# A change to a kernel

A Trainium2 kernel in raw Bass. Each change is traced through the code before it is run; then its result is given, and at the end why.

## The inputs

The reference program's inputs, by name, type and shape:

~~~text
x: float32 [128, 32, 128]
ctx_1024: float32 [128, 257, 128]
mask_BxS2_bk0: bool [128, 257]
mask_Bx1x1xS2_if1: int32 [128, 1, 1, 257]
L0_xattn_g1: float32 [128]
L0_xattn_b1: float32 [128]
L0_xattn_g2: float32 [128]
L0_xattn_b2: float32 [128]
L0_xattn_Wq: float32 [128, 1024]
L0_xattn_Wkv: float32 [128, 2048]
L0_xattn_Wout: float32 [1024, 128]
L0_attn_W_in: float32 [128, 128]
L0_attn_b_in: float32 [128]
L0_attn_W_gate: float32 [128, 128]
L0_attn_b_gate: float32 [128]
L0_attn_forget_lambda: float32 [128]
L0_ffn_w_gate: float32 [384, 128]
L0_ffn_w_up: float32 [384, 128]
L0_ffn_w_down: float32 [128, 384]
L1_xattn_W_q: float32 [128, 128]
L1_xattn_b_q: float32 [128]
L1_xattn_W_k: float32 [128, 128]
L1_xattn_b_k: float32 [128]
L1_xattn_W_v: float32 [128, 128]
L1_xattn_b_v: float32 [128]
L1_xattn_W_o: float32 [128, 128]
L1_xattn_b_o: float32 [128]
L1_attn_W_qkv: float32 [128, 384]
L1_attn_b_qkv: float32 [384]
L1_attn_W_proj: float32 [128, 128]
L1_attn_b_proj: float32 [128]
L1_ffn_gate_w: float32 [16, 128]
L1_ffn_w_gate_up: float32 [16, 128, 128]
L1_ffn_w_down: float32 [16, 64, 128]
L1_ffn_shared_w_gate: float32 [352, 128]
L1_ffn_shared_w_up: float32 [352, 128]
L1_ffn_shared_w_down: float32 [128, 352]
L1_ffn_shared_gate_w: float32 [1, 128]
~~~

## The kernel

This version passes the check below. Parts that the changes do not touch are left out, as marked.

~~~python
from contextlib import ExitStack
import numpy as np
import concourse.bass as bass
from concourse import mybir
F32 = mybir.dt.float32
BF16 = mybir.dt.bfloat16
F32R = mybir.dt.float32r
U8 = mybir.dt.uint8
I32 = mybir.dt.int32
ALU = mybir.AluOpType
ACT = mybir.ActivationFunctionType
AX = mybir.AxisListType
ABSMAX = bass.bass_isa.ReduceOp.absmax
ds = bass.ds
P = 128
B, L, D = 128, 32, 128
N_CTX = 257
# ... lines 18 to 21 left out
CHUNKS = TOK // CH
# ... lines 23 to 140 left out
def setup(k, io):
    nc = k.nc
    keep = k.keep
    sb = lambda name, shape, dt=F32: keep.enter_context(nc.sbuf_tensor(name, shape, dt))
# ... lines 145 to 175 left out
    with ExitStack() as stack:
# ... lines 177 to 195 left out
        stats_ready = k.sem("x_stats_ready")
# ... lines 197 to 368 left out
def xattn0_inputs(k, io, stack):
# ... lines 370 to 372 left out
    with ExitStack() as st:
# ... lines 374 to 384 left out
        with nc.Block() as block:
# ... lines 386 to 429 left out
            def _(act):
                act.sem_inc(copied, 2)
                with act.Fori(0, CHUNKS // 2) as g:
                    c = g * 2
                    for u in range(2):
                        act.wait_ge(turned, c + (u + 3))
                        nc.scalar.activation(k.latT[:, ds((c + u) * CH, CH)], bank[u][:], ACT.Identity, bias=k.b2c,
                                             scale=k.g2c).then_inc(copied, 1)
# ... lines 438 to 450 left out
def xattn0(k, io):
    nc = k.nc
    with ExitStack() as stack:
        xattn0_inputs(k, io, stack)
        sb = lambda name, shape, dt=F32: stack.enter_context(nc.sbuf_tensor(name, shape, dt))
        psum = lambda name: stack.enter_context(nc.psum_tensor(name, [P, CH], F32))
        sem = k.sem
# ... lines 458 to 465 left out
        bias = sb("a_bias", [P, 8, KEYS0])
# ... lines 467 to 489 left out
        x_stats_ready = sem("a_x_stats_ready")
# ... lines 491 to 498 left out
        with nc.Block() as block:
# ... lines 500 to 531 left out
            def _(pool):
# ... lines 533 to 536 left out
                nc.gpsimd.memset(bias[:, :, 2 * P:2 * P + L], 0.0).then_inc(zeroed, 1)
                spread = lambda a: a[:].unsqueeze(1).broadcast_to([P, 2, D])
                def step(g, j):
# ... lines 540 to 552 left out
                    if b == 3 and live(g, j, 8):
# ... lines 554 to 564 left out
                        nc.gpsimd.tensor_scalar(bias[:, slots, 0:2 * P], kept[:, u, :, 0:2 * P], NEG0, -NEG0, ALU.mult, ALU.add)
                        nc.gpsimd.tensor_scalar(bias[:, slots, KEYS0 - 1:KEYS0], kept[:, u, :, 2 * P:N_CTX], NEG0, -NEG0,
# ... lines 567 to 569 left out
            def _(dve):
                def mask(g, j, grp):
# ... lines 572 to 575 left out
                    nc.vector.tensor_tensor_reduce(
                        out=neg[:, grp, :], in0=score_ps[grp % 2][:, 0:KEYS0], in1=bias[:, n, :], scale=-DH0 ** -0.5,
                        scalar=3.4e38, op0=ALU.add, op1=ALU.min, accum_out=nmax[:, par, grp:grp + 1]).then_inc(masked, 1)
                def step(g, j):
# ... lines 580 to 632 left out
                    if b == 0 and live(g, j, -1):
                        wait_apart(k, dve, x_added, t)
                        tile_stats(k, t - 1).then_inc(x_stats_ready, 1)
                dve.wait_ge(zeroed, 1)
                run_steps(dve, step, LEAD, LAG)
                dve.wait_ge(x_stats_ready, TILES)
            @block.scalar
            def _(act):
                def exp(g, j, grp):
                    s, par = g * 8 + j, (j + 1) % 2
                    act.wait_ge(masked, s * 4 + (5 + grp))
                    nc.scalar.activation(prob[:, par, grp, :], neg[:, grp, :], ACT.Exp, bias=nmax[:, par, grp:grp + 1],
                                         scale=-1.0, accum_out=rsum[:, par, grp:grp + 1]).then_inc(exped, 1)
                def normalise(g, j, grp):
                    part = prob[:, (j + 1) % 2, grp, 0:2 * P]
                    return nc.scalar.activation(part, part, ACT.Copy, scale=rinv[:, (j + 1) % 2, grp:grp + 1])
# ... lines 649 to 703 left out
                        wait(pe, probT_ready[2], s)
                    for grp in range(GROUPS):
                        last = nc.tensor.transpose(turn_ps[kt][:, grp * P:(grp + 1) * P],
                                                   prob[:, j % 2, grp, kt * P:(kt + 1) * P], k.ident[:])
                    last.then_inc(turned[kt], 1)
                def turn_tails(g, j):
                    pe.wait_ge(tail_prob_ready, g * 8 + j + 1)
                    wait_apart(k, pe, probT_ready[0], g * 8 + j + 1)
                    for i in range(2):
                        last = nc.tensor.transpose(turn_ps[0][:, i * P:(i + 1) * P], prob_tail[:, j % 2, i].rearrange("p f n -> p (f n)"), k.ident[:])
                    last.then_inc(turned[2], 1)
                def values(g, j, kt):
                    s = g * 8 + j
                    pe.wait_ge(probT_ready[kt], s + 1)
                    if kt == 0:
                        wait(pe, oT_ready, s)
                    for half in range(2):
                        nc.tensor.matmul(out_ps[:, half, 0:2 * P], xn[:, j, kt, :], probT[:, kt, half * 2 * P:(half + 1) * 2 * P],
                                         start=(kt == 0), stop=False)
                def tail_values(g, j):
                    s = g * 8 + j
                    pe.wait_ge(probT_ready[2], s + 1)
                    if j % 4 == 0:
                        pe.wait_ge(tail_loaded[j // 4], (g + 1) * 64)
                    for half in range(2):
                        rows = slice(half * HALF, (half + 1) * HALF)
                        last = nc.tensor.matmul(out_ps[:, half, 0:2 * P], tail[rows, j, :], probT[rows, 2, 0:2 * P], start=False, stop=True)
                    last.then_inc(out_ready, 1)
                def query(g, j):
                    ahead, hg = quarter(j % 4)
                    t = tile_of(g, j)
                    wait(pe, q_copied, (t + ahead) * 4 + hg)
                    for h in range(4):
                        last = nc.tensor.matmul(q_ps[:, h * P:(h + 1) * P], k.A[:, 4 * hg + h, :],
                                                k.latT[:, ds((t + ahead) * P, P)], start=True, stop=True)
                    last.then_inc(q_ready, 1)
                def step(g, j):
                    s, t, u, b = g * 8 + j, tile_of(g, j), j // 4, j % 4
                    here, ahead = live(g, j, 0), live(g, j, 1)
                    if ahead:
                        score(g, j, 0)
                        score(g, j, 1)
                    if here:
                        turn(g, j, 0)
                        turn(g, j, 1)
                    if ahead:
                        score(g, j, 2)
                        score(g, j, 3)
                    if live(g, j, 4 * quarter(b)[0] - b):
                        query(g, j)
                    if b == 0 and live(g, j, -1):
                        pe.wait_ge(oT_ready, s)
                        wait(pe, xnT_ready, s + 3 if live(g, j, 2) else B)
                        for h in range(H):
                            last = nc.tensor.matmul(proj_ps, oT[:, h, :], k.U[:, h, :], start=(h == 0), stop=(h == H - 1))
                        last.then_inc(proj_ready, 1)
                    if here:
                        values(g, j, 0)
                        turn_tails(g, j)
                    if live(g, j, 3):
                        n = (j + 3) % 8
                        pe.wait_ge(xn_ready, s + 4)
                        wait(pe, xnT_ready, s + 3)
                        if b == 0:
                            wait(pe, x_added, t)
                        for kt in range(2):
                            last = nc.tensor.transpose(ctx_ps[:, kt * P:(kt + 1) * P], xn[:, n, kt, :], k.ident[:])
                        last.then_inc(ctx_turned, 1)
                    if here:
                        values(g, j, 1)
                        tail_values(g, j)
                run_steps(pe, step, LEAD, LAG)
    k.xattn0_weights.close()
def rglru0(k, io):
    nc = k.nc
    with ExitStack() as stack:
        sb = lambda name, shape: stack.enter_context(nc.sbuf_tensor(name, shape, F32))
        psum = lambda name: stack.enter_context(nc.psum_tensor(name, [P, CH], F32))
        sem = k.sem
        yT = sb("r_yT", [P, TOK])
# ... lines 784 to 789 stand in the diff
        gates_done, gates_read, chain = sem("r_gates_done"), sem("r_gates_read"), sem("r_softplus_chain")
        with nc.Block() as block:
            @block.tensor
            def _(pe):
                with pe.Fori(0, CHUNKS // 2) as g:
                    c = g * 2
                    for u in range(2):
                        pe.wait_ge(gates_read, c + (u + 1))
                        y = yT[:, ds((c + u) * CH, CH)]
                        nc.tensor.matmul(in_ps[u][:], k.w_in[:], y, start=True, stop=True)
                        nc.tensor.matmul(rec_ps[u][:], k.w_gate[:], y, start=True, stop=True).then_inc(gates_done, 1)
            @block.scalar
            def _(act):
                act.wait_ge(chain, 1)
                nc.scalar.activation(sp_[:, 1:2], sp_[:, 0:1], ACT.Exp, scale=-1.0).then_inc(chain, 1)
                act.sem_inc(gates_read, 2)
                def gates(c):
                    for u in range(2):
                        act.wait_ge(gates_done, c + (u + 1))
                        cols = ds((c + u) * CH, CH)
                        nc.scalar.activation(gate_in[:, cols], in_ps[u][:], ACT.Sigmoid, bias=k.b_in)
                        nc.scalar.activation(alpha[:, cols], rec_ps[u][:], ACT.Sigmoid, bias=k.b_gate).then_inc(gates_read, 1)
                gates(0)
                with act.Fori(1, CHUNKS // 2) as g:
                    gates(g * 2)
                act.wait_ge(gates_read, CHUNKS + 2)
                act.wait_ge(chain, 17)
                nc.scalar.activation(alpha[:], alpha[:], ACT.Exp, scale=sp_[:, 5:6]).then_inc(gates_read, 1)
                act.wait_ge(gates_read, CHUNKS + 3)
            @block.vector
            def _(dve):
                size, e, q, q2, t, rate = (sp_[:, j:j + 1] for j in range(6))
                nc.vector.scalar_tensor_tensor(size, k.lam, -1.0, k.lam, ALU.mult, ALU.max).then_inc(chain, 1)
                dve.wait_ge(chain, 2)
                nc.vector.tensor_scalar(q, e, 2.0, None, ALU.add).then_inc(chain, 1)
                dve.wait_ge(chain, 3)
                nc.vector.reciprocal(q, q).then_inc(chain, 1)
                dve.wait_ge(chain, 4)
                nc.vector.tensor_tensor(q, q, e, ALU.mult).then_inc(chain, 1)
                dve.wait_ge(chain, 5)
                nc.vector.tensor_tensor(q2, q, q, ALU.mult).then_inc(chain, 1)
                dve.wait_ge(chain, 6)
                nc.vector.tensor_scalar(t, q2, 1.0 / 17, None, ALU.mult).then_inc(chain, 1)
                for n, odd in enumerate((15, 13, 11, 9, 7, 5, 3)):
                    dve.wait_ge(chain, 7 + n)
                    nc.vector.scalar_tensor_tensor(t, t, 1.0 / odd, q2, ALU.add, ALU.mult).then_inc(chain, 1)
                dve.wait_ge(chain, 14)
                nc.vector.scalar_tensor_tensor(t, t, 1.0, q, ALU.add, ALU.mult).then_inc(chain, 1)
                nc.vector.tensor_scalar(q2, k.lam, 0.0, -8.0, ALU.max, ALU.mult).then_inc(chain, 1)
                dve.wait_ge(chain, 16)
                nc.vector.scalar_tensor_tensor(rate, t, -16.0, q2, ALU.mult, ALU.add).then_inc(chain, 1)
# ... lines 841 to 850 stand in the diff
                    for u in range(2):
                        a = alpha[:, ds((c + u) * CH, CH)]
                        pool.wait_ge(rooted, c + (u + 1))
                        nc.gpsimd.tensor_tensor(square[:, u], a, a, ALU.mult).then_inc(squared, 1)
                        pool.wait_ge(scanned, c + (u + 1))
                        nc.gpsimd.tensor_tensor(drive[:, u], gate_in[:, ds((c + u) * CH, CH)], yT[:, ds((c + u) * CH, CH)], ALU.mult)\
# ... lines 857 to 876 stand in the diff
                    dve.wait_ge(drive_ready, c + (u + 1))
                    nc.vector.tensor_tensor(drive[:, u], drive[:, u], beta[:, u], ALU.mult).then_inc(half_driven, 1)
                    dve.wait_ge(half_driven, c + (u + 1))
                    dve.wait_ge(cleared, c + (u + 1))
                    dve.wait_ge(turned, c + (u + 1))
                    nc.vector.tensor_tensor_scan(h[:, u], alpha[:, cols], drive[:, u], 0.0, ALU.mult, ALU.add)\
                        .then_inc(scanned, 1)
                def add(g, u):
                    c = g * 2
                    dve.wait_ge(turned, c + (u + 3))
                    xc = k.x[:, ds((c + u) * CH, CH)]
# ... lines 888 to 910 stand in the diff
                pe.sem_inc(turned, 2)
                with pe.Fori(0, CHUNKS // 2) as g:
                    c = g * 2
                    for u in range(2):
                        pe.wait_ge(scanned, c + (u + 3))
                        pe.wait_ge(added, c + 1)
                        for j in range(4):
                            last = nc.tensor.transpose(hT_ps[u][:, j * P:(j + 1) * P], h[:, u, j * P:(j + 1) * P], k.ident[:])
                        last.then_inc(turned, 1)
def tensor_scale(k, name, stack, maxima, factor=None):
    nc = k.nc
    n = maxima.shape[1]
    q = stack.enter_context(nc.sbuf_tensor(f"{name}_scale", [P, 4, n], F32))
    chain, reduced = k.sem(f"{name}_chain"), k.sem(f"{name}_reduced")
    with nc.Block() as block:
        @block.vector
        def _(dve):
            nc.vector.tensor_reduce(q[:, 0], maxima, AX.X, ALU.max, apply_absolute_value=True).then_inc(chain, 1)
            dve.wait_ge(reduced, 1)
            scaled = 1
            if factor is not None:
                nc.vector.tensor_scalar(q[:, 1], q[:, 1], factor, None, ALU.mult).then_inc(chain, 1)
                scaled = 2
                dve.wait_ge(chain, scaled)
            nc.vector.tensor_scalar(q[:, 2], q[:, 1], 1.0 / QMAX, 1e-12, ALU.mult, ALU.max).then_inc(chain, 1)
            dve.wait_ge(chain, scaled + 1)
            nc.vector.reciprocal(q[:, 3], q[:, 2]).then_inc(chain, 1)
            dve.wait_ge(chain, scaled + 2)
            if factor is not None:
                nc.vector.tensor_scalar(q[:, 3], q[:, 3], factor, None, ALU.mult).then_inc(chain, 1)
                dve.wait_ge(chain, scaled + 3)
        @block.gpsimd
        def _(pool):
            pool.wait_ge(chain, 1)
            nc.gpsimd.partition_all_reduce(q[:, 1], q[:, 0], P, ABSMAX).then_inc(reduced, 1)
            pool.wait_ge(reduced, 1)
    return [(q[:, 2, t:t + 1], q[:, 3, t:t + 1]) for t in range(n)]
def ffn0(k, io):
    nc = k.nc
    with ExitStack() as stack:
        sb = lambda name, shape: stack.enter_context(nc.sbuf_tensor(name, shape, F32))
        sem = k.sem
        yT = sb("f_yT", [P, TOK])
        layer_norm_T(k, "f_ln", yT)
        up, gate = sb("f_up", [P, FB0, TOK]), sb("f_gate", [P, FB0, TOK])
        maxima = sb("f_max", [P, 2, CHUNKS, FB0])
        W = 2 * CH
        ITEMS = FB0 * TOK // W
        part = sb("f_part", [P, 3, W])
        gs_max, o_max = sb("f_gs_max", [P, 1, ITEMS]), sb("f_o_max", [P, 1, ITEMS])
        [(step, inv)] = tensor_scale(k, "f_y", stack, yT[:].unsqueeze(1))
        with ExitStack() as st:
            halves = lambda name, n: st.enter_context(nc.sbuf_tensor(f"f_{name}", [P, 2, n], F32R))
            y, w_up, w_gate = halves("y", TOK), halves("w_up", FF0), halves("w_gate", FF0)
            weights = ((w_up, k.f_up), (w_gate, k.f_gate))
            up_ps, gate_ps = ([st.enter_context(nc.psum_tensor(f"f_{n}{j}", [P, CH], F32)) for j in range(FB0)] for n in ("up", "gate"))
            scaled, y_ready, y_hi, y_lo, w_hi, w_lo = (sem(f"f_{n}") for n in ("y_scaled", "y_ready", "y_hi", "y_lo", "w_hi", "w_lo"))
            done = {"up": sem("f_up_done"), "gate": sem("f_gate_done")}
            copied = {"up": sem("f_up_copied"), "gate": sem("f_gate_copied")}
            maxed = {"up": sem("f_up_maxed"), "gate": sem("f_gate_maxed")}
            sides = (("up", up, up_ps, w_up), ("gate", gate, gate_ps, w_gate))
            with nc.Block() as block:
                @block.scalar
                def _(act):
                    def scale(c):
                        cols = ds(c * CH, CH)
                        nc.scalar.activation(yT[:, cols], yT[:, cols], ACT.Identity, bias=k.rne[:], scale=inv).then_inc(scaled, 1)
                    scale(0)
                    for w, whole in weights:
                        nc.scalar.activation(w[:, HI], whole[:], ACT.Copy).then_inc(w_hi, 1)
                    scale(1)
                    act.sem_inc(copied["gate"], FB0)
                    act.sem_inc(copied["up"], FB0)
                    def upper_half(c):
                        wait_apart(k, act, y_ready, c + 1)
                        nc.scalar.activation(y[:, HI, ds(c * CH, CH)], yT[:, ds(c * CH, CH)], ACT.Copy).then_inc(y_hi, 1)
                    def chunk(c, more):
                        if more:
                            upper_half(c + 1)
                        for n, t, ps, w in sides:
# ... lines 991 to 994 left out
                    with act.Fori(2, CHUNKS) as c:
                        scale(c)
# ... lines 997 to 1002 left out
                def _(dve):
# ... lines 1004 to 1007 left out
                    def chunk(c, more):
                        if more:
# ... lines 1010 to 1050 left out
        with nc.Block() as block:
            @block.scalar
            def _(act):
                def step(n, u):
                    static = isinstance(n, int)
                    if not static or n + 2 < ITEMS:
                        nc.scalar.activation(item(all_gate, n + 2), item(all_gate, n + 2), ACT.Identity, bias=k.rne[:], scale=gate_inv)\
                            .then_inc(g_scaled, 1)
                    if not static or n >= 0:
# ... lines 1060 to 1062 left out
                        nc.scalar.activation(part[:, u, :], item(all_gate, n), ACT.Sigmoid, scale=gate_step).then_inc(sig_ready, 1)
# ... lines 1064 to 1105 left out
        with nc.Block() as block:
            @block.scalar
            def _(act):
                with act.Fori(0, ITEMS // 2) as g:
                    for u in range(2):
                        n = g * 2 + u
                        nc.scalar.activation(item(all_up, n), item(all_up, n), ACT.Identity, bias=k.rne[:], scale=up_inv).then_inc(up_scaled, 1)
                        nc.scalar.activation(item(all_gate, n), item(all_gate, n), ACT.Identity, bias=k.rne[:], scale=gs_inv)\
# ... lines 1114 to 1145 left out
        x_stats_ready, o_scaled, o_quantised, down_done, down_copied, turned, added = (
            sem(f"f_{n}") for n in ("x_stats_ready", "o_scaled", "o_quantised", "down_done", "down_copied", "turned", "added"))
        with nc.Block() as block:
            @block.scalar
            def _(act):
                def scale_o(c):
                    o = up[:, :, ds(c * CH, CH)]
                    nc.scalar.activation(o, o, ACT.Identity, bias=k.rne[:], scale=o_inv).then_inc(o_scaled, 1)
                def two_chunks(c, more):
                    for u in range(2):
                        if more:
                            scale_o(c + (2 + u))
                        act.wait_ge(down_done, c + (u + 1))
                        act.wait_ge(turned, c + (u + 1))
                        nc.scalar.activation(part[:, u, 0:CH], down_ps[u][:], ACT.Copy).then_inc(down_copied, 1)
# ... lines 1161 to 1164 left out
                with act.Fori(0, CHUNKS // 2 - 1) as g:
                    two_chunks(g * 2, True)
                two_chunks(CHUNKS - 2, False)
            @block.vector
            def _(dve):
# ... lines 1170 to 1173 left out
                def two_chunks(c, more):
                    for u in range(2):
                        if more:
                            quantise(c + (2 + u))
                        dve.wait_ge(turned, c + (u + 3))
                        xc = k.x[:, ds((c + u) * CH, CH)]
                        nc.vector.tensor_tensor(xc, turn_ps[u][:], xc, ALU.add).then_inc(added, 1)
                    wait_apart(k, dve, added, c + 3)
                    for j in range(8):
                        last = tile_stats(k, c * 4 + j)
                    last.then_inc(x_stats_ready, 1)
# ... lines 1185 to 1187 left out
                with dve.Fori(0, CHUNKS // 2 - 1) as g:
                    two_chunks(g * 2, True)
                two_chunks(CHUNKS - 2, False)
                dve.wait_ge(x_stats_ready, CHUNKS // 2)
# ... lines 1192 to 1210 left out
def xattn1(k, io):
    nc = k.nc
    sem = k.sem
    with ExitStack() as stack:
        sb = lambda name, shape, dt=F32: stack.enter_context(nc.sbuf_tensor(name, shape, dt))
        q_all = sb("b_q", [P, TOK])
        tailT = sb("b_tailT", [P, B])
        with ExitStack() as st:
# ... lines 1219 to 1226 left out
            with nc.Block() as block:
# ... lines 1228 to 1249 left out
                def _(act):
                    act.sem_inc(copied, 2)
                    with act.Fori(0, CHUNKS // 2) as g:
                        c = g * 2
                        for u in range(2):
                            act.wait_ge(projected, c + (u + 1))
                            nc.scalar.activation(q_all[:, ds((c + u) * CH, CH)], q_ps[u][:], ACT.Identity, bias=k.bq1).then_inc(copied, 1)
# ... lines 1257 to 1267 left out
        bias = sb("b_bias", [P, 8, N_CTX])
# ... lines 1269 to 1295 left out
        x_stats_ready, biased = sem("b_x_stats_ready"), sem("b_biased")
# ... lines 1297 to 1301 left out
        with nc.Block() as block:
# ... lines 1303 to 1330 left out
            def _(pool):
                def step(g, j):
# ... lines 1333 to 1355 left out
                    if b == 3 and live(g, j, 8):
# ... lines 1357 to 1362 left out
                        nc.gpsimd.tensor_scalar(bias[:, slots, :], kept[:, u], NEG1, -NEG1, ALU.mult, ALU.add).then_inc(keys_ready, 1)
                run_steps(pool, step, LEAD)
            @block.vector
            def _(dve):
                def mask(g, j, grp):
# ... lines 1368 to 1372 left out
                    nc.vector.tensor_tensor_reduce(
                        out=neg[:, par, grp, :], in0=score_ps[grp][:, 0:N_CTX], in1=bias[:, n, :], scale=-DH1 ** -0.5,
                        scalar=3.4e38, op0=ALU.add, op1=ALU.min, accum_out=nmax[:, par, grp:grp + 1]).then_inc(masked, 1)
                def step(g, j):
# ... lines 1377 to 1401 left out
                    if b == 1 and live(g, j, -4):
# ... lines 1403 to 1407 left out
                        tile_stats(k, t - 1).then_inc(x_stats_ready, 1)
# ... lines 1409 to 1413 left out
                dve.wait_ge(x_stats_ready, TILES)
            @block.scalar
            def _(act):
                def exp(g, j, grp):
                    s, n, par = g * 8 + j, (j + 2) % 4, j % 2
                    act.wait_ge(masked, s * 4 + (9 + grp))
                    nc.scalar.activation(prob[:, n, grp, :], neg[:, par, grp, :], ACT.Exp, bias=nmax[:, par, grp:grp + 1],
                                         scale=-1.0, accum_out=rsum[:, n, grp:grp + 1]).then_inc(exped, 1)
                def step(g, j):
# ... lines 1423 to 1438 left out
                    if b == 0 and live(g, j, -1):
                        act.wait_ge(sum_ready, t)
                        wait(act, proj_ready, t - 1)
                        nc.scalar.activation(oT[:], oT_sum[:], ACT.Identity, bias=k.bv1).then_inc(oT_ready, 1)
# ... lines 1443 to 1535 left out
def attn1(k, io):
    nc = k.nc
    sem = k.sem
    POOL_HEADS = 12
    with ExitStack() as stack:
        sb = lambda name, shape, dt=F32: stack.enter_context(nc.sbuf_tensor(name, shape, dt))
# ... lines 1542 to 1560 left out
        x_stats_ready = sem("s_x_stats_ready")
        LEAD, LAG = 5, 2
        row_wide = lambda a, n: a.unsqueeze(2).broadcast_to([P, H, n])
        with nc.Block() as block:
# ... lines 1565 to 1583 left out
            def _(dve):
                def step(g, u):
# ... lines 1586 to 1607 left out
                    if live_tile(g, u, -2):
                        wait_apart(k, dve, x_added, t - 1)
                        tile_stats(k, t - 2).then_inc(x_stats_ready, 1)
# ... lines 1611 to 1627 left out
                dve.wait_ge(x_stats_ready, TILES)
            @block.scalar
            def _(act):
                def step(g, u):
# ... lines 1632 to 1636 left out
                    if live_tile(g, u, 2):
# ... lines 1638 to 1640 left out
                        for h in range(POOL_HEADS, H):
                            last = nc.scalar.activation(spread[:, n, :, h, :], keys[:, n].rearrange("p (b l) -> p b l", l=L), ACT.Copy,
                                                        scale=k.head_of_feature[:, h:h + 1])
# ... lines 1644 to 1647 left out
                    if live_tile(g, u, 1):
# ... lines 1649 to 1651 left out
                        nc.scalar.activation(expd[:, n], shifted[:, n], ACT.Exp, scale=DH1 ** -0.5).then_inc(exped, 1)
                    if live_tile(g, u, 3):
# ... lines 1654 to 1657 left out
                        nc.scalar.activation(q[:, n], qk_ps[:, 0:P], ACT.Identity, bias=k.bq2).then_inc(q_ready, 1)
                        nc.scalar.activation(keys[:, n], qk_ps[:, P:2 * P], ACT.Identity, bias=k.bk2).then_inc(keys_ready, 1)
                    if live_tile(g, u, -1):
                        act.wait_ge(out_turned, t)
                        nc.scalar.activation(oT[:], proj_ps[:, 0:P], ACT.Identity, bias=k.bv2).then_inc(oT_ready, 1)
# ... lines 1663 to 1725 left out
def moe_routing(k, yT, y, combT, share, sh_row, weights, loads):
    nc = k.nc
    sem = k.sem
    GRP = CH // P
    with ExitStack() as stack:
        sb = lambda name, shape, dt=F32: stack.enter_context(nc.sbuf_tensor(name, shape, dt))
# ... lines 1732 to 1800 left out
        with nc.Block() as block:
            @block.vector
            def _(dve):
                def mark(n, x, top, top_rank, one):
# ... lines 1805 to 1812 left out
                    nc.vector.tensor_tensor(one[:], marked[:], wide(top_rank[:]), ALU.is_equal).then_inc(chain, 1)
# ... lines 1814 to 1900 left out
    sem = k.sem
# ... lines 1902 to 1904 left out
        sb = lambda name, shape: stack.enter_context(nc.sbuf_tensor(name, shape, F32))
# ... lines 1906 to 2082 left out
    def sem(name):
        k.in_use.append(nc.alloc_semaphore(name=name))
        return k.in_use[-1]
    k.sem = sem
# ... lines 2087 to 2152 left out
~~~

## The check

Each version is built for the chip and then run in the instruction-level simulator with its race detector on. The run must end, and the outputs must be finite and agree with the reference within bounds. A version can fail by a data race, a semaphore race, a deadlock, NaN or inf, wrong values, a read of memory that it has not written, or a refusal by the build. The simulator fills memory that was never written with NaN and refuses most reads of bytes that still belong to an earlier tile.

## Change 1, to the kernel above

~~~diff
--- before.py
+++ after.py
@@ -784,6 +784,7 @@
         layer_norm_T(k, "r_ln", yT)
         gate_in, alpha = sb("r_gate_in", [P, TOK]), sb("r_alpha", [P, TOK])
         sp_ = sb("r_softplus", [P, 6])
+        one = sb("r_one", [P, 1])
         beta, square, drive, h = (sb(f"r_{n}", [P, 2, CH]) for n in ("beta", "square", "drive", "h"))
         in_ps, rec_ps = [psum("r_in0"), psum("r_in1")], [psum("r_rec0"), psum("r_rec1")]
         hT_ps = [psum("r_hT0"), psum("r_hT1")]
@@ -841,10 +842,11 @@
                 dve.wait_ge(chain, 17)
         squared, rooted, beta_ready, drive_ready, cleared, scanned, turned, added = (
             sem(f"r_{n}") for n in ("squared", "rooted", "beta_ready", "drive_ready", "cleared", "scanned", "turned", "added"))
-        half_driven, x_stats_ready = sem("r_half_driven"), sem("r_x_stats_ready")
+        half_driven, x_stats_ready, one_ready = sem("r_half_driven"), sem("r_x_stats_ready"), sem("r_one_ready")
         with nc.Block() as block:
             @block.gpsimd
             def _(pool):
+                nc.gpsimd.memset(one[:], 1.0).then_inc(one_ready, 1)
                 pool.sem_inc(rooted, 2)
                 with pool.Fori(0, CHUNKS // 2) as g:
                     c = g * 2
@@ -857,20 +859,21 @@
                             .then_inc(drive_ready, 1)
             @block.scalar
             def _(act):
+                act.wait_ge(one_ready, 1)
                 with act.Fori(0, CHUNKS // 2) as g:
                     c = g * 2
                     for u in range(2):
+                        act.wait_ge(squared, c + (u + 1))
+                        act.wait_ge(scanned, c + (u + 1))
+                        nc.scalar.activation(beta[:, u], square[:, u], ACT.Identity, bias=one[:], scale=-1.0).then_inc(beta_ready, 1)
                         act.wait_ge(beta_ready, c + (u + 1))
                         nc.scalar.activation(beta[:, u], beta[:, u], ACT.Sqrt, bias=k.tiny[:]).then_inc(rooted, 1)
             @block.vector
             def _(dve):
-                def start(g, u):
-                    c = g * 2
-                    dve.wait_ge(squared, c + (u + 1))
-                    nc.vector.tensor_scalar(beta[:, u], square[:, u], -1.0, 1.0, ALU.mult, ALU.add).then_inc(beta_ready, 1)
                 def finish(g, u):
                     c = g * 2
                     cols = ds((c + u) * CH, CH)
+                    dve.wait_ge(squared, c + (u + 1))
                     nc.vector.tensor_copy(alpha[:, ds((c + u) * CH, CH)].rearrange("p (b l) -> p b l", l=L)[:, :, 0:1],
                                           k.zero[:].unsqueeze(1).broadcast_to([P, CH // L, 1])).then_inc(cleared, 1)
                     dve.wait_ge(rooted, c + (u + 3))
@@ -888,23 +891,17 @@
                     nc.vector.tensor_tensor(xc, hT_ps[u][:], xc, ALU.add).then_inc(added, 1)
                 dve.sem_inc(added, 1)
                 dve.sem_inc(scanned, 2)
-                def two_chunks(g, more):
+                def two_chunks(g):
                     finish(g, 0)
                     finish(g, 1)
-                    if more:
-                        start(g + 1, 0)
-                        start(g + 1, 1)
                     add(g, 0)
                     add(g, 1)
                     wait_apart(k, dve, added, g * 2 + 3)
                     for j in range(8):
                         last = tile_stats(k, g * 8 + j)
                     last.then_inc(x_stats_ready, 1)
-                start(0, 0)
-                start(0, 1)
-                with dve.Fori(0, CHUNKS // 2 - 1) as g:
-                    two_chunks(g, True)
-                two_chunks(CHUNKS // 2 - 1, False)
+                with dve.Fori(0, CHUNKS // 2) as g:
+                    two_chunks(g)
                 dve.wait_ge(x_stats_ready, CHUNKS // 2)
             @block.tensor
             def _(pe):
~~~

### Trace

1. Hunks in order.
 - Hunk 1 adds the SBUF buffer `one`, `[P, 1]` fp32, named `r_one`.
 - Hunk 2 adds the semaphore `one_ready` and a Pool memset of `one` ahead of `pool.sem_inc(rooted, 2)`.
 - Hunk 3, scalar: adds waits on `one_ready`, `squared` and `scanned`, and an Identity activation `square[:, u]` -> `beta[:, u]` that increments `beta_ready`.
 - Hunk 3, vector: deletes `start` and puts the `squared` wait at the top of `finish`.
 - Hunk 4 drops the `more` parameter and the `start` calls, and makes the DVE loop `Fori(0, CHUNKS // 2)` with no static last trip.
 - No PSUM bank changes hands.

2. New operand `one`. The writer is `nc.gpsimd.memset(one[:], 1.0).then_inc(one_ready, 1)`, and the reader is `bias=one[:]` on ScalarE. Could the bias be read before it is written? `act.wait_ge(one_ready, 1)` stands before the loop, and the only increment is attached to the memset. The Trainium skill's GPSIMD reference says completion of a Pool write means that the data has landed in SBUF, so value 1 covers all 128 partitions. Nothing writes `one` again. A `[P, 1]` fp32 pointer bias with an immediate scale is a form that ScalarE takes. The buffer adds 4 bytes of payload per partition, so no space sum is needed. The names `r_one` and `r_one_ready` appear nowhere else in the printed part of `rglru0`.

3. Does the memset disturb `pool.sem_inc(rooted, 2)`? The sequencer increment may fire while the memset runs. It guards only the first two square writes, which do not touch `one`. The other increments of `rooted` come from ACT's Sqrt. The first of them follows `squared >= 1`, and that Pool multiply itself waited for `rooted >= 1`, which only the `sem_inc` can meet at that point. So the initial 2 precedes every ACT increment, and no wait can be met by the wrong one.

4. ACT, first trips. From the block, `scanned` starts with `dve.sem_inc(scanned, 2)`, which the DVE queue runs before its loop.
 - Chunk 0 (g=0, u=0): needs `squared >= 1` and `scanned >= 1`. Identity writes beta[0], `beta_ready` becomes 1, the wait for 1 passes, and Sqrt brings `rooted` to 3.
 - Chunk 1: needs `squared >= 2` and `scanned >= 2`. `beta_ready` becomes 2 and `rooted` 4.
 - Chunk 2 (g=1, u=0): needs `squared >= 3` and `scanned >= 3`, which is the scan of chunk 0.
 
 The same-engine read after write on beta is the pattern that the ScalarE queue order alone would not protect, and `act.wait_ge(beta_ready, c + (u + 1))` covers it with a completion count. ACT is now the sole incrementer of `beta_ready`.

5. Is beta[0] overwritten by chunk 2 while DVE still reads it for chunk 0? The reader is `nc.vector.tensor_tensor(drive[:, u], drive[:, u], beta[:, u], ALU.mult).then_inc(half_driven, 1)`. DVE waits `half_driven >= 1` before issuing the scan of chunk 0, and only that scan takes `scanned` from 2 to 3. ACT's wait for 3 therefore follows the read. For chunk 3 the value is 4, the scan of chunk 1, by the same chain. The old Sqrt on beta[0] is also behind it, through `rooted >= 3` on DVE. This write was formerly ordered by DVE's own `half_driven` wait, and the new `scanned` wait replaces that order.

6. Is square[0] overwritten early now that its reader has moved to ACT? Pool's chunk 2 waits `rooted >= 3`. That count comes from the Sqrt of chunk 0, issued after `beta_ready >= 1`, which is completion of the Identity that read square[0]. The read is finished. On the forward side, `squared >= c + (u + 1)` stands before each Identity.

7. `finish` on DVE. The removed `start` carried the wait on `squared` that also kept the `alpha` column clear behind Pool's read of `alpha`. Does that protection survive? `dve.wait_ge(squared, c + (u + 1))` now stands immediately before the `tensor_copy` into `alpha`. Chunk 0 waits for 1, chunk 1 for 2, chunk 2 for 3: each is the multiply that read exactly those columns. Beta reaches DVE only through `rooted >= c + (u + 3)`: 3 for chunk 0, 4 for chunk 1, which are the two Sqrts.

8. Can the engines lock now that DVE no longer runs ahead? The values for g=0 and g=1:
 - Pool chunk 0 passes on `rooted` 2 and `scanned` 2, and gives `squared` 1 and `drive_ready` 1. Chunk 1 does the same without needing a scan.
 - ACT gives `rooted` 3 and 4. DVE scans chunks 0 and 1, taking `scanned` to 3 and 4; `turned` 2 from PE's `sem_inc` is enough.
 - PE waits `scanned >= 3` and `added >= 1`, the latter from `dve.sem_inc(added, 1)`, and brings `turned` to 3, then 4. DVE's `add` waits for 3 and 4, so `added` becomes 3.
 - g=1: Pool waits `rooted >= 3` and `scanned >= 3`; ACT waits `squared >= 3` and `scanned >= 3`. Neither depends on a DVE instruction behind the next `finish`. PE's `added >= 3` is met.
 
 With C = CHUNKS, the last trip has c = C-2: ACT asks for `scanned` C-1 and C, which are the scans of chunks C-4 and C-3, already done. DVE asks for `rooted` C+1 and C+2, exactly ACT's total. The circle never closes.

9. Loop rewrite. Formerly C/2-1 dynamic trips and one static trip; now C/2 dynamic trips. `x_stats_ready` gets C/2 increments, matching `dve.wait_ge(x_stats_ready, CHUNKS // 2)`. `two_chunks(g)` uses `g * 8 + j` and `g * 2 + 3`, expressions already formed from the register. The bodies of `wait_apart` and `tile_stats` are left out; their arguments per trip are unchanged. Indices stop at chunk C-1, inside `TOK`. The old `g + 1` look-ahead had needed the static trip, and it is gone.

10. Values. Step 4's Identity computes `-1.0 * square + 1` in one rounding. The old form multiplied by -1.0, which is exact, then added 1. The rounded result is the same fp32 number, and the table gives identity a budget of 1 ULP in the Trainium skill's ScalarE page. Sqrt still adds `k.tiny[:]`. Any small negative from the subtraction would have been there before too, as the inputs are unchanged. The skill says cheap functions such as identity are in every table set, and the back end places loads, so alternating with Sqrt is not a correctness matter.

11. Block end. `one_ready` and the last `beta_ready` are awaited by ACT, the last `rooted` by DVE, and the last `squared` by both. The last `scanned` is awaited by PE, which takes `turned` to C+2 for DVE's `add`. No new completion is left unobserved.

12. Weighing. No fault was found in order, count, operand or arithmetic. The riskiest new access is ACT's write of `beta[:, u]` over data that DVE read two chunks earlier, and it is closed by `act.wait_ge(scanned, c + (u + 1))` together with DVE's `half_driven` wait before the scan. The forecast is that the check is met; the remaining doubt lies in the unseen helpers and the semaphore pool.

Verdict before the run: it passes the check (chance of passing: 93 in 100).

### Result

The version passed the check. It also gave the right result on a Trainium2 chip.

## Why change 1 passed

A near version failed with a data race:

~~~text
RaceCondition: Single-core race (core 0)
WRITE(r_alpha) without proper synchronization with prior op READ(r_alpha) which is Pool instruction #743, but this WRITE is only synchronized with Pool instructions through #741.
Prior Instruction I-5173 :  PL TensorTensor out=[dt.float32@r_square_set:[[1024, 128], [1, 512]]] in=[dt.float32@r_alpha_set:R[Pool_tmp_5178][[4096, 128], [1, 512]], dt.float32@r_alpha_set:R[Pool_tmp_5178][[4096, 128], [1, 512]]] op=AluOpType.mult  update:S[r_squared]++1
Current Instruction I-5239 : DVE TensorCopy out=[dt.float32@r_alpha_set:R[DVE_tmp_5246][[4096, 128], [32, 16]]] in=[dt.float32@zero_set:[[1, 128], [0, 16], [1, 1]]]  update:S[r_cleared]++1
~~~

From that version to this one:

~~~diff
--- before.py
+++ after.py
@@ -874,4 +874,5 @@
                     c = g * 2
                     cols = ds((c + u) * CH, CH)
+                    dve.wait_ge(squared, c + (u + 1))
                     nc.vector.tensor_copy(alpha[:, ds((c + u) * CH, CH)].rearrange("p (b l) -> p b l", l=L)[:, :, 0:1],
                                           k.zero[:].unsqueeze(1).broadcast_to([P, CH // L, 1])).then_inc(cleared, 1)
~~~

The place where this change could most easily have broken is the clear of `alpha`. Pool reads a chunk of it in `nc.gpsimd.tensor_tensor(square[:, u], a, a, ALU.mult).then_inc(squared, 1)`. DVE then zeroes the first column of each sequence in the same chunk, through `nc.vector.tensor_copy(alpha[...]...)`.

In the passing kernel the protection was `dve.wait_ge(squared, c + (u + 1))` inside `start`, issued for each chunk before its `finish`. The change moves that computation to ScalarE and deletes `start`. The wait that remains on ACT orders ACT, not DVE. DVE's wait on `rooted` would imply the square is done, but it stands after the clear.

The near version differs by one line, the `squared` wait at the top of `finish`. Its message names this pair: I-5173, Pool #743, reading `r_alpha` into `r_square`, and I-5239, the DVE copy of `zero` into `r_alpha`, synchronized with Pool only through #741. With the line, chunk 0 waits for 1, chunk 1 for 2 and chunk 2 for 3, each the completion of the multiply that read those columns.

The rule is in the message: a write needs synchronization with the prior read. The architecture page agrees that engines are ordered only by semaphores. The near version on a chip: not run. This version gave the right result there.

The trace in hindsight. The forecast was right. Step 7 decided it: it saw that `start` had also guarded `alpha` and found the replacement wait before the copy. The near version's message confirms that this wait is needed.

One false statement, in step 8: "`rooted` C+1 and C+2, exactly ACT's total". ACT adds only C; the value C+2 also contains the 2 of `pool.sem_inc(rooted, 2)`. The wait can still be met, so the conclusion stands.

Steps 9 and 12 left the bodies of `wait_apart` and `tile_stats` and the semaphore supply open. The simulator pass settles them for this build, and the chip run gave the right values. The orders traced in steps 5 and 6, for `beta` and `square`, agree with the clean race check.

To carry over. When a computation moves to another engine and its old block is deleted, check for each wait in that block which later writes on the old engine it also ordered, and that such a wait still stands before them there.
